# Softmax denominators in the attention loop: pair sums moved to accumulating DMAs, with the score ring, code buffer and mask slots resized

A Trainium2 kernel in raw Bass, reviewed for correctness before it was run.

## The reference

~~~python
import numpy as np
import jax
import jax.numpy as jnp
def _softmax(x, axis=-1):
    return jax.nn.softmax(x, axis=axis)
def _gelu(x):
    return jax.nn.gelu(x, approximate=True)
def _silu(x):
    return jax.nn.silu(x)
def _sigmoid(x):
    return jax.nn.sigmoid(x)
def _layernorm(x, axis=-1, eps=1e-05):
    m = jnp.mean(x, axis=axis, keepdims=True)
    v = jnp.var(x, axis=axis, keepdims=True)
    return (x - m) / jnp.sqrt(v + eps)
def _scatter_add(tgt, idx, src, axis=0):
    return tgt.at[idx].add(src)
def _segment_sum(src, seg, n):
    return jax.ops.segment_sum(src, seg, n)
kernel_name = 'mk_adj_preln_d2_adj_r2_0a3ae3'
def setup_inputs(seed: int=0):
    np.random.seed(seed)
    _w = jnp.asarray
    def _rec_inputs():
        import jax
        import jax.numpy as jnp
        _gk = jax.random.key(seed)
        x = -9.806e-05 + 1 * jax.random.normal(jax.random.fold_in(_gk, 1), (4096, 64), jnp.float32)
        _a = jax.random.bernoulli(jax.random.fold_in(_gk, 2), 0.000976562, (4096, 4096))
        _a = jnp.logical_or(_a, jnp.swapaxes(_a, -1, -2))
        _a = jnp.logical_or(_a, jnp.eye(4096, dtype=bool))
        adj = _a.astype(jnp.int32)
        return (x, adj)
    x, adj = _rec_inputs()
    def _L0_gnn_setup():
        import jax, jax.numpy as jnp
        import numpy as np
        ALPHA = 0.2
        NEG_BIG = -9000000000000000.0
        key = jax.random.key(seed)
        k1, k2, k3, k4, k5 = jax.random.split(key, 5)
        N, M, F_in, F_out = (4096, 4096, 64, 64)
        item_embs = jax.random.normal(k1, (N, F_in), dtype=jnp.float32)
        entity_embs = jax.random.normal(k2, (M, F_in), dtype=jnp.float32)
        adj = jax.random.randint(k3, (N, M), 0, 2, dtype=jnp.int32)
        W = jax.random.normal(k4, (F_in, F_out), dtype=jnp.float32)
        a = jax.random.normal(k5, (2 * F_out, 1), dtype=jnp.float32)
        return {'item_embs': item_embs, 'entity_embs': entity_embs, 'adj': adj, 'W': W, 'a': a}
    _L0_gnn_all = _L0_gnn_setup()
    _L0_gnn_in = {k: v for k, v in _L0_gnn_all.items() if k in ('entity_embs', 'W', 'a')}
    del _L0_gnn_all
    def _L1_gnn_setup():
        import jax, jax.numpy as jnp
        import numpy as np
        N = 8192
        D = 64
        key = jax.random.key(seed)
        kx, ka = jax.random.split(key)
        x = jax.random.normal(kx, (N, D), dtype=jnp.float32)
        adj = jax.random.randint(ka, (N, N), 0, 2, dtype=jnp.int32)
        return {'x': x, 'adj': adj}
    _L1_gnn_all = _L1_gnn_setup()
    _L1_gnn_in = {k: v for k, v in _L1_gnn_all.items() if k in ()}
    del _L1_gnn_all
    return {'x': x, 'adj': adj, 'L0_gnn_entity_embs': _L0_gnn_in['entity_embs'], 'L0_gnn_W': _L0_gnn_in['W'], 'L0_gnn_a': _L0_gnn_in['a']}
def reference(x, adj, L0_gnn_entity_embs, L0_gnn_W, L0_gnn_a):
    import jax
    import jax.numpy as jnp
    def _L0_gnn_ref(item_embs, entity_embs, adj, W, a):
        import jax, jax.numpy as jnp
        import numpy as np
        ALPHA = 0.2
        NEG_BIG = -9000000000000000.0
        F_out = W.shape[1]
        Wh = item_embs @ W
        We = entity_embs @ W
        a1 = a[:F_out, 0]
        a2 = a[F_out:, 0]
        scores = (Wh @ a1)[:, None] + (We @ a2)[None, :]
        e = jnp.where(scores > 0, scores, ALPHA * scores)
        e = jnp.where(adj > 0, e, NEG_BIG)
        attention = jax.nn.softmax(e, axis=1)
        entity_emb_weighted = attention @ entity_embs
        h_prime = entity_emb_weighted + item_embs
        return jax.nn.elu(h_prime)
    def _L1_gnn_ref(x, adj):
        import jax, jax.numpy as jnp
        import numpy as np
        N = 8192
        D = 64
        a = (adj == 1).astype(x.dtype)
        return jnp.matmul(a, x) + x
    h = jnp.maximum(_layernorm(x, axis=-1), 0.0)
    x = x + _L0_gnn_ref(h, L0_gnn_entity_embs, adj, L0_gnn_W, L0_gnn_a)
    h = jnp.maximum(_layernorm(x, axis=-1), 0.0)
    x = x + _L1_gnn_ref(h, adj)
    return x
_drawn_inputs = setup_inputs
def setup_inputs(seed=0):
    import zlib
    import numpy as np
    out = dict(_drawn_inputs(seed))
    spreads = {}
    factors = {}
    for name, (base, spread) in spreads.items():
        noise = np.random.default_rng([zlib.crc32(name.encode()), seed]).standard_normal(out[name].shape)
        drawn = base * np.exp(spread * noise) if base else spread * noise
        out[name] = jnp.asarray(drawn.astype(out[name].dtype))
    for name, factor in factors.items():
        out[name] = (out[name] * factor).astype(out[name].dtype)
    return out
~~~

## The kernel before

This version passed the check below.

Parts that the change does not touch are left out, as marked.

~~~python
from contextlib import ExitStack
import concourse.bass as bass
from concourse import mybir
P = 128
F32 = mybir.dt.float32
BF16 = mybir.dt.bfloat16
FP8 = mybir.dt.float8e4
I32 = mybir.dt.int32
U16 = mybir.dt.uint16
U8 = mybir.dt.uint8
I8 = mybir.dt.int8
ALU = mybir.AluOpType
ACT = mybir.ActivationFunctionType
X = mybir.AxisListType.X
ALPHA = 0.2
EPS = 1e-5
HALF = 512
SUB = HALF // P
HALVES = (1, 1, 2, 2, 2)
CHUNK = 2048
UNIT = 2 * CHUNK
SLOTS = 28
YS = 5
KC = 32
STEPS = 18
SHIFT = 13
BASE = 6
ROUND = 1.5 * 2.0 ** 23
FLOOR = 16.0
EDGE = 56
CODE = 256 - EDGE - 48
SPAN = 46.0
NONE = 128.0
STEP = 8.0
ORDER = ((1, 0), (1, 1), (0, 0), (0, 1), (2, 0), (2, 1), (2, 2), (2, 3), (3, 0), (3, 1), (3, 2), (3, 3),
         (0, 2), (0, 3), (3, 4), (3, 5), (1, 2), (1, 3),
         (0, 4), (0, 5), (1, 4), (1, 5), (2, 4), (2, 5),
         (0, 6), (0, 7), (1, 6), (1, 7), (2, 6), (2, 7), (3, 6), (3, 7))
PIECE_AT = (49, 53, 59, 63, 70, 74, 79, 83, 88, 92, 96, 100, 104, 108, 112, 116, 120, 124)
PIECES = len(PIECE_AT)
VISITS = (1, 3, 7)
OPENS = (0, 2, 4, 8, 12, 16, 22)
PART_AT = (75, 91, 123)
UNDER_WAY = 11
def graph_layers(nc, adj_t, xt, ent, w_t, a_cols, eye, out, N, M, D):
    NB = len(HALVES)
    NH = N // HALF
    NP = NH // 2
    NT = M // P
    IT = N // P
    NQ = NT // 4
    first = [sum(HALVES[:b]) for b in range(NB + 1)]
    chunk0 = [f * NQ for f in first]
    NC = chunk0[NB]
    NC_STEPS = [NT * m // 2 for m in HALVES]
    start_of = [sum(NC_STEPS[:b]) for b in range(NB + 1)]
    STEPS_ALL = start_of[NB]
    def width(b):
        return HALVES[b] * HALF
    def block_at(n):
        b = max(b for b in range(NB) if start_of[b] <= n)
        return b, n - start_of[b]
    def single(b):
        return HALVES[b] == 1
    def pair(b):
        return first[b] // 2
    def cols(b):
        return slice(first[b] % 2 * HALF, first[b] % 2 * HALF + width(b))
    def tiles(b):
        return 4 // HALVES[b]
    def block_of(q):
        return max(b for b in range(NB) if chunk0[b] <= q)
    def step_of(p):
        b = block_of(p)
        return start_of[b] + (p - chunk0[b]) * 2
    def step_past(p):
        return step_of(p) + 2
    def unit_at(b, u):
        return chunk0[b] // 2 + u
    def steps_of(U):
# ... lines 81 to 86 left out
    NU = NC // 2
    def last_piece(U):
        return max(v for v, (p, j) in enumerate(ORDER) if 2 * U in chunks_of(p, j) or 2 * U + 1 in chunks_of(p, j))
    def free_at(U):
        v = last_piece(U)
        return max(steps_of(U), PIECE_AT[v] + SUB if v < PIECES else STEPS_ALL)
    free_first = sorted(range(SLOTS), key=free_at)
    slot_of = list(range(SLOTS)) + free_first[:NU - SLOTS]
    def chunk_at(q):
        return slot_of[q // 2], q % 2 * CHUNK
    def landed_of(q):
        return slot_of[q // 2] * 2 + q % 2, 16 * (1 + (q // 2 >= SLOTS))
    def landed_at(q):
        return min(24, max(0, int(q * 1.27 - 14.2))) if q < 32 else 2 * (q - 24) + 7
    def sum_at(b, k):
        n = landed_at(chunk0[b] + (k + 1) * HALVES[b] - 1) + (b >= 3)
        return max(n, read_at(b - 1) + 2) if b >= 2 else n
    def read_at(b):
        return sum_at(b, NQ - 1) + 1
    SROWS = [None, 2, 16, 14]
    TURN = [read_at(b + 1) - start_of[b] + 1 for b in range(NB - 1)]
    LARGEST = [t + 2 for t in TURN]
    SHIFTS = LARGEST
    VROWS = [t + 1 for t in SHIFTS]
    FIN = [dict(den=1, comb=2, back=3, inv=4, bc=5, t=6, e=6, c=8, xc=9, sq=9, var=10, vs=11, hi=14, r=15, mid=15,
                lo=17)] + [
           dict(den=1, comb=None, back=None, inv=2, bc=3, t=4, e=4, c=6, xc=7, sq=7, var=8, vs=9, hi=12, r=13, mid=13,
                lo=15)] * (NP - 2)
    LONE_AT = 12
    NORM = {2: dict(dev=1, h=4), 3: dict(dev=3, h=6)}
    COLS_AT = (13, 20, 22)
    ctx = ExitStack()
    with ctx:
        def sb(name, shape, dt):
            return ctx.enter_context(nc.sbuf_tensor(name, shape, dt))
        def ps(name, shape, dt=F32):
            return ctx.enter_context(nc.psum_tensor(name, shape, dt))
        def sem(name):
            return ctx.enter_context(nc.semaphore(name))
        am = sb("am", [P, SLOTS, UNIT], FP8)
        coded = sb("coded", [P, 2, UNIT], U8)
        yp = sb("yp", [P, YS, 2 * HALF], F32)
        s8b = sb("s8b", [P, 2, 2 * HALF], F32)
        vx = sb("vx", [P, 2, 2 * HALF], U8)
        gmax = sb("gmax", [P, 2 * HALF], F32)
        xs = sb("xs", [P, NP, HALF], F32)
        h0 = sb("h0", [P, NP, HALF], F32)
        enta = sb("enta", [P, NT, D + 1], F32)
        h3 = sb("h3", [P, IT, 3 * D], BF16)
        gtab = sb("gtab", [P, NT, KC], BF16)
        num = sb("num", [P, HALF], F32)
        ta = sb("ta", [P, HALF], F32)
        tm = sb("tm", [P, HALF], F32)
        rs = sb("rs", [P, HALF], F32)
        rows = sb("rows", [P, HALF], F32)
        mats = sb("mats", [P, 5, P], F32)
        eyeb = sb("eyeb", [P, P], BF16)
        onesf = sb("onesf", [P, P], F32)
        w8 = sb("w8", [P, P], F32)
        w8s = sb("w8s", [P, 2], F32)
# ... lines 147 to 151 left out
        tcol = sb("tcol", [P, NT], F32)
        t8neg = sb("t8neg", [P, NT], F32)
        tbias = sb("tbias", [P, NT], F32)
        pw = sb("pw", [P, NT], I32)
# ... lines 156 to 178 left out
        cols32 = turn32.rearrange("p (c k) -> p c k", k=32)[:, :, 0:1]
        prod = am[:, SLOTS - 2:SLOTS].rearrange("p c n -> p (c n)").bitcast(F32).rearrange("p (t d) -> p t d", d=D)
        wt_sb = num[0:D, 0:2 * D]
        arep = num[0:D, 2 * D:2 * D + P]
# ... lines 183 to 188 left out
        def masks(v, i, s):
            p, j = ORDER[v]
            if p == 0:
                slot, at = chunk_at(chunk0[s] + j)
                at += i * HALF
            else:
                slot, at = chunk_at(chunks_of(p, j)[i // 2])
                at += i % 2 * 2 * HALF + s * HALF
            return am[:, slot, at:at + HALF]
        def diagonal(v):
            p, j = ORDER[v]
            slot, at = chunk_at(chunk0[j % 2] + j) if p == 0 else chunk_at(chunks_of(p, j)[0])
            step = HALF + P if p == 0 else 2 * HALF + P
            at += slot * UNIT + (j % 2 * HALF if p else 0)
            return am_flat[:, at:at + SUB * step].rearrange("p (i k) -> p i k", k=step)[:, :, 0:P]
        def part(k):
# ... lines 205 to 208 left out
        rowp = pa[:, 3]
        def acc2(b):
            return pb[:, (2, 1)[b % 2]]
        dens = pb[:, 0]
        def gather(v):
            p = ORDER[v][0]
            return pb[:, 3] if v <= VISITS[-1] else (pa[:, 0], pa[:, 1], pb[:, 1], pb[:, 3])[p]
        def bank_s(i):
            return (rowp, turned)[i]
# ... lines 218 to 222 left out
        def bank_c(p):
            return pa[:, 1] if p == 0 else pb[:, 3]
        ld_w = sem("ld_w")
        ld_eye = sem("ld_eye")
        ld_ent = sem("ld_ent")
        ld_x = sem("ld_x")
        landed = [sem(f"landed{k}") for k in range(2 * SLOTS)]
        out_done = sem("out_done")
        consts = sem("consts")
# ... lines 232 to 254 left out
        rstd0_ps = sem("rstd0_ps")
        h0_ready = sem("h0_ready")
        s8c_ps = sem("s8c_ps")
        s_col = sem("s_col")
        srow_ps = sem("srow_ps")
        s8_ready = sem("s8_ready")
        g_done = sem("g_done")
        gmax_ready = sem("gmax_ready")
        gt_ps = sem("gt_ps")
        um_ready = sem("um_ready")
        vb_ready = sem("vb_ready")
        vrow_ps = sem("vrow_ps")
        vx_ready = sem("vx_ready")
        lone_ready = sem("lone_ready")
        coded_ready = sem("coded_ready")
        wn_ps = sem("wn_ps")
        wn_sb = sem("wn_sb")
        wn_ready = sem("wn_ready")
        part_added = sem("part_added")
        y_made = sem("y_made")
        exp_done = sem("exp_done")
        pv_done = sem("pv_done")
        den_sb = sem("den_sb")
        num_sb = sem("num_sb")
        comb_ps = sem("comb_ps")
        inv_in = sem("inv_in")
        comb_sb = sem("comb_sb")
        inv_sb = sem("inv_sb")
        inv_ps = sem("inv_ps")
        a_ready = sem("a_ready")
        neg_ready = sem("neg_ready")
        expm_ready = sem("expm_ready")
        c_ready = sem("c_ready")
        xc_ps = sem("xc_ps")
        sq_ready = sem("sq_ready")
        var_ps = sem("var_ps")
        relu_ready = sem("relu_ready")
        var_sb = sem("var_sb")
        rstd_ready = sem("rstd_ready")
        hh_ready = sem("hh_ready")
        hn_ps = sem("hn_ps")
# ... lines 296 to 308 left out
        OWN = [v for v, (p, j) in enumerate(ORDER) if j // 2 == p]
# ... lines 310 to 313 left out
        def _(sp):
            sp.dma_start(wt_sb, w_t).then_inc(ld_w, 16)
            sp.dma_start(a_sb[:], a_cols).then_inc(ld_w, 16)
            sp.dma_start(enta[:], ent).then_inc(ld_ent, 16)
            sp.dma_start(mats[:], eye).then_inc(ld_eye, 16)
            sp.dma_start(xs[:], xt).then_inc(ld_x, 16)
            for p in range(NP):
                sp.wait_ge(out_ready, p + 1)
                sp.dma_start(out[p], yp[:, p, 0:HALF]).then_inc(out_done, 16)
            sp.wait_ge(out_done, 16 * NP)
        @block.gpsimd
        def _(pool):
            g = nc.gpsimd
            steps = [0]
            def link(ins):
                steps[0] += 1
                ins.then_inc(pool_chain, 1)
                pool.wait_ge(pool_chain, steps[0])
            def load(q):
                if q // 2 == SLOTS - 2:
                    pool.wait_ge(m2_ready, 1)
                if q >= UNDER_WAY:
                    k, n = landed_of(q - UNDER_WAY)
                    pool.wait_ge(landed[k], n)
                if q // 2 >= SLOTS:
                    U = slot_of[q // 2]
                    pool.wait_ge(coded_ready, U + 1)
                    pool.wait_ge(piece_done, last_piece(U) + 1)
                slot, at = chunk_at(q)
                pool.dma_start(am[:, slot, at:at + CHUNK], adj_t[q]).then_inc(landed[landed_of(q)[0]], 16)
            g.iota(krow, [[1, KC]], base=0, channel_multiplier=0,
                   allow_small_or_imprecise_dtypes=True).then_inc(consts, 1)
# ... lines 346 to 348 left out
            g.tensor_scalar(wk[:], wk[:], float(STEPS), 0.0, ALU.mult, ALU.add).then_inc(consts, 1)
            g.memset(onesf[:], 1.0).then_inc(consts, 1)
            g.memset(half[:], 0.5).then_inc(consts, 1)
            g.memset(mhalf[:], -0.5).then_inc(consts, 1)
            pool.wait_ge(consts, 5)
            for q in range(4):
                load(q)
            pool.wait_ge(w1_sb, 1)
            g.tensor_tensor(w8[:], onesf[:], w1c[:].to_broadcast([P, P]), ALU.mult).then_inc(w8_ready, 1)
            pool.wait_ge(wn_sb, 1)
            link(g.tensor_tensor(wn[:], wn[:], half[:], ALU.pow))
            g.tensor_scalar(wn[:], wn[:], 1.001 * D ** 0.5, 0.0, ALU.mult, ALU.add).then_inc(wn_ready, 1)
            pool.wait_ge(ld_eye, 16)
            link(g.tensor_tensor(w8s[:], w1c[:].to_broadcast([P, 2]), mean2, ALU.mult))
            g.tensor_scalar(w8s[:], w8s[:], float(D), 0.0, ALU.mult, ALU.add).then_inc(w8_ready, 1)
            def deviations_first(p):
                pool.wait_ge(var0_sb, p + 1)
                link(g.tensor_scalar(rstd0[:, p], rstd0[:, p], 1.0, EPS, ALU.mult, ALU.add))
                g.tensor_tensor(rstd0[:, p], rstd0[:, p], mhalf[:], ALU.pow).then_inc(sd_ready, 1)
# ... lines 368 to 374 left out
            deviations_first(3)
            pool.wait_ge(esum_sb, 1)
            def third(k, dst):
                return g.tensor_tensor(dst, esp[:, 0], eyef[:, k:k + 1].to_broadcast([P, D + 1]), ALU.mult)
# ... lines 379 to 388 left out
            link(g.tensor_copy(esp[:, 0], esum[:, 0]))
            link(third(2, esum[:, 1]))
            g.tensor_tensor(esp[:, 1], esp[:, 1], esum[:, 1], ALU.add).then_inc(esp_ready, 1)
            def deviations(b):
                pool.wait_ge(var_sb, b + 1)
                link(g.tensor_scalar(rstd[:], rstd[:], 1.0, EPS, ALU.mult, ALU.add))
                g.tensor_tensor(rstd[:], rstd[:], mhalf[:], ALU.pow).then_inc(rstd_ready, 1)
            def own(w):
                p, j = ORDER[w]
                pool.wait_ge(eyeb_ready, 1)
                pool.wait_ge(coded_ready, chunks_of(p, j)[j % 2 if p == 0 else 0] // 2 + 1)
                e = diagonal(w)
                g.tensor_tensor(e, e, eyeb[:].unsqueeze(1).to_broadcast([P, SUB, P]), ALU.add,
                                saturate=False).then_inc(own_ready, 1)
            def load_step(q):
                if q // 2 < SLOTS:
                    return max(0, int((q - 24) * 1.4))
                return free_at(slot_of[q // 2])
            q = 24
            for n in range(STEPS_ALL):
                b, jt = block_at(n)
                while q < NC and load_step(q) <= n:
                    load(q)
                    q += 1
                if b >= 2 and jt == FIN[b - 2]["vs"] + 1:
                    deviations(b - 2)
                for w in OWN:
                    if w < PIECES and n == own_at(w):
                        own(w)
            for w in OWN[4:6]:
                own(w)
            deviations(NP - 1)
            for w in OWN[6:]:
                own(w)
        @block.scalar
        def _(act):
            sc = nc.scalar
            act.wait_ge(wrow_ps, 1)
            sc.copy(wrow, turned[:, 0:D]).then_inc(wrow_sb, 1)
            sc.activation(w1c[:], turned[:, D:D + 1], ACT.Copy, scale=1 - ALPHA).then_inc(w1_sb, 1)
# ... lines 429 to 441 left out
            def v_rows(b, h):
                i = h - first[b]
                act.wait_ge(vrow_ps, h + 1)
                if b >= 3 and i == 0:
                    act.wait_ge(coded_ready, chunk0[b - 1] // 2)
                    act.wait_ge(lone_ready, b - 1)
                at = h % 2 * HALF
                sc.copy(vx[:, pair(b) % 2, at:at + HALF], bank_s(i)).then_inc(vx_ready, 1)
            def sums_out(b):
                act.wait_ge(pv_done, start_of[b + 1])
                if single(b):
                    if b == 0:
                        act.wait_ge(esp_ready, 1)
                    sc.copy((tm, rs)[b][:], dens).then_inc(den_sb, 2)
                    sc.copy((ta, num)[b][:], acc2(b)).then_inc(num_sb, 2)
                    return
                p = pair(b)
                act.wait_ge(inv_ps, p)
                act.wait_ge(a_ready, p)
                act.wait_ge(h_ready, p)
                sc.copy(inv, dens[D:P, :]).then_inc(den_sb, 1)
                sc.copy(rs[D:P], dens[0:D, :]).then_inc(den_sb, 1)
                sc.copy(num[:], acc2(b)).then_inc(num_sb, 2)
            def combined():
                act.wait_ge(comb_ps, 1)
# ... lines 467 to 576 left out
        def _(dve):
# ... lines 578 to 583 left out
            def normed(p):
                dve.wait_ge(rstd0_ps, p + 1)
                dve.wait_ge(x0_relu, p + 1)
                v.tensor_tensor(h0[:, p], h0[:, p], bank_n(p), ALU.mult).then_inc(h0_ready, 1)
            dve.wait_ge(ld_w, 32)
            v.tensor_copy(arep, a_sb[:, 1:2].to_broadcast([D, P])).then_inc(arep_ready, 1)
            dve.wait_ge(wrow_sb, 1)
            dve.wait_ge(ld_ent, 16)
            link(v.tensor_tensor(prod, enta[:, :, 0:D], wrow.unsqueeze(1).to_broadcast([P, NT, D]), ALU.mult))
            link(v.tensor_reduce(tcol[:], prod, X, ALU.add))
            v.tensor_reduce(m2[:, 0:1], tcol[:], X, ALU.max)
# ... lines 595 to 632 left out
            link(v.tensor_scalar(lim[:, 8:9], delta[:, 1:2], -1.0, None, ALU.mult))
            v.tensor_scalar(t8neg[:], tcol[:], ALPHA - 1.0, delta[:, 1:2], ALU.mult, ALU.mult)
            v.tensor_scalar(tbias[:], tcol[:], lim[:, 10:11], None, ALU.add).then_inc(tb_ready, 1)
            def read_sums(b):
                W = width(b)
# ... lines 638 to 650 left out
            def shifts(b):
                s = HALVES[b] * SUB
                dve.wait_ge(um_ready, first[b + 1])
                dve.wait_ge(s_col, 1 if pair(b) == 0 else 2)
                link(v.tensor_scalar(vq[:, 0, 0:s], um[:, 0:s], lim[:, 5:6], lim[:, 7:8], ALU.mult, ALU.add))
                link(v.tensor_tensor(vq[:, 1, 0:s], vq[:, 0, 0:s], s8c[:, first[b] * SUB:first[b + 1] * SUB], ALU.add))
                link(v.scalar_tensor_tensor(out=vq[:, 2, 0:s], in0=vq[:, 0, 0:s], scalar=ALPHA, in1=vq[:, 1, 0:s],
                                            op0=ALU.mult, op1=ALU.max))
                link(v.tensor_scalar(vq[:, 1, 0:s], vq[:, 2, 0:s], lim[:, 8:9], lim[:, 11:12], ALU.mult, ALU.add))
                link(v.scalar_tensor_tensor(out=vq[:, 0, 0:s], in0=um[:, 0:s], scalar=STEPS / 2.0, in1=vq[:, 1, 0:s],
                                            op0=ALU.is_ge, op1=ALU.mult))
                if b >= 1:
                    dve.wait_ge(vrow_ps, first[b])
                v.tensor_scalar(vb[:, 0:s], vq[:, 0, 0:s], NONE, None, ALU.add).then_inc(vb_ready, 1)
            def put_codes(b, u):
                U = unit_at(b, u)
                if u == 0:
                    dve.wait_ge(vx_ready, first[b + 1])
                t = 2 * tiles(b)
                v.tensor_tensor(coded[:, U % 2].bitcast(U16).rearrange("p (t i) -> p t i", t=t),
                                am[:, slot_of[U]].bitcast(U16).rearrange("p (t i) -> p t i", t=t),
                                vx[:, pair(b) % 2, cols(b)].bitcast(U16).unsqueeze(1).to_broadcast(
                                    [P, t, width(b) // 2]), ALU.add).then_inc(coded_ready, 1)
            def lone_rows(b):
                dve.wait_ge(vx_ready, first[b + 1])
                if b >= 2:
                    dve.wait_ge(pv_done, start_of[b - 1] + LONE_AT + 2)
                v.tensor_scalar(lone[:, cols(b)], vx[0:3, pair(b) % 2, cols(b)], NONE, None,
                                ALU.is_equal).then_inc(lone_ready, 1)
            def inverses(b):
                if b == 0:
                    dve.wait_ge(inv_in, 1)
                else:
                    dve.wait_ge(den_sb, 2 * (b + 2))
                    link(v.tensor_tensor(inv, inv, rs[D:P], ALU.add))
                link(v.transpose(turn32, inv))
                link(v.reciprocal(cols32, cols32))
                v.transpose(inv, turn32).then_inc(inv_sb, 1)
            def weighted(b):
                dve.wait_ge(inv_ps, b + 1)
                if b == 0:
                    dve.wait_ge(comb_sb, 1)
                else:
                    dve.wait_ge(num_sb, 2 * (b + 2))
                    dve.wait_ge(hn_ps, b)
# ... lines 696 to 721 left out
                dve.wait_ge(xc_ps, unit_of(2 * p + 1))
                v.tensor_tensor(xs[:, p], xs[:, p], part(k), ALU.add).then_inc(part_added, 1)
            normed(0)
            normed(1)
            dve.wait_ge(eyeb_ready, 1)
            read_sums(0)
            largest(0, 0)
            shifts(0)
            put_codes(0, 0)
            lone_rows(0)
            for n in range(STEPS_ALL):
                b, jt = block_at(n)
                W = width(b)
                c = jt // 2
                if jt == 0:
                    dve.wait_ge(s8_ready, 2 * (pair(b) + 1))
                if jt % SUB == 0:
                    dve.wait_ge(coded_ready, unit_at(b, c // 2) + 1)
                if n >= YS:
                    dve.wait_ge(pv_done, n - YS + 1)
                m = 2 // HALVES[b]
                for r in range(m):
                    at = jt * m + r
                    e = jt % SUB * 2 * HALF + r * HALF
                    y = v.scalar_tensor_tensor(out=yp[:, n % YS, r * HALF:r * HALF + W], in0=s8b[:, pair(b) % 2, cols(b)],
                                               scalar=t8neg[:, at:at + 1], in1=coded[:, unit_at(b, c // 2) % 2, e:e + W].bitcast(I8),
                                               op0=ALU.max, op1=ALU.add)
                y.then_inc(y_made, 1)
                if jt % SUB == SUB - 1 and c + 1 < HALVES[b] * NQ:
                    put_codes(b, c // 2 + 1)
                if b >= 2:
                    f = FIN[b - 2]
                    if jt == f["inv"]:
                        inverses(b - 2)
                    if jt == f["t"]:
                        weighted(b - 2)
                    if jt == f["c"]:
                        rows_on(b - 2)
                    if jt == f["r"]:
                        rests(b - 2)
                    if jt == f["lo"]:
                        lasts(b - 2)
                for k, at in enumerate(PART_AT):
                    if n == at:
                        add_part(k)
# ... lines 767 to 786 left out
            for p in range(NP):
                dve.wait_ge(piece_done, 26 + 2 * p)
                v.scalar_tensor_tensor(out=yp[:, p, 0:HALF], in0=gather(24 + 2 * p), scalar=-1.0, in1=xs[:, p],
                                       op0=ALU.add, op1=ALU.add).then_inc(out_ready, 1)
        @block.tensor
        def _(pe):
# ... lines 793 to 798 left out
            def variance(p):
# ... lines 800 to 804 left out
                for c in range(SUB):
                    at = (p * SUB + c) * 2
                    mm = t.matmul(rowp[:, at:at + 2], sq0[:, p, c * P:(c + 1) * P], mean2, start=True, stop=True)
                mm.then_inc(var0_ps, 1)
            def deviation(p):
                pe.wait_ge(sd_ready, p + 1)
                pe.wait_ge(x0_relu, p + 1)
                for c in range(SUB):
                    for s in range(2):
                        k = s * SUB + c
                        mm = t.matmul(bank_n(p)[s * D:(s + 1) * D, c * P:(c + 1) * P],
                                      rstd0[:, p, k:k + 1].to_broadcast([P, D]), eyef,
                                      start=True, stop=True, tile_position=(0, s * D))
                mm.then_inc(rstd0_ps, 1)
            def s_rows(p):
                pe.wait_ge(h0_ready, p + 1)
                pe.wait_ge(w8_ready, 2)
                if p == 0:
                    pe.wait_ge(var0_sb, 2)
                    pe.wait_ge(gtab_ready, 1)
                else:
                    pe.wait_ge(vx_ready, 2 * p)
                    pe.wait_ge(s8_ready, 2 * p)
# ... lines 828 to 833 left out
            def s_cols(p):
                pe.wait_ge(h0_ready, 1 if p == 0 else NP)
                for c in range(SUB):
                    at = (p * SUB + c) * 2
                    mm = t.matmul(bank_c(p)[:, at:at + 2], h0[:, p, c * P:(c + 1) * P], w8s[:], start=True, stop=True)
                mm.then_inc(s8c_ps, 1)
            def biggest(b, k):
                m, T, W = HALVES[b], tiles(b), width(b)
                for q in range(chunk0[b] + k * m, chunk0[b] + (k + 1) * m):
                    pe.wait_ge(landed[landed_of(q)[0]], landed_of(q)[1])
                if b == 1 and k == 0:
                    pe.wait_ge(s_col, 1)
                if b >= 2 and k == 0:
                    pe.wait_ge(gmax_ready, b)
                for i in range(m):
                    for g in range(4):
                        jt = 4 * k + g
                        slot, at = chunk_at(chunk0[b] + jt // T)
                        at += jt % T * W + i * HALF
                        mm = t.matmul(pa[g * KC:(g + 1) * KC, first[b] % 2 + i], gtab[:, jt],
                                      am[:, slot, at:at + HALF],
                                      start=(k == 0), stop=(k == NQ - 1), tile_position=(0, g * KC))
                mm.then_inc(g_done, 1)
            def turn(b, h):
                i = h - first[b]
# ... lines 859 to 862 left out
                for c in range(SUB):
                    mm = t.transpose(bank_t(i)[:, c * P:(c + 1) * P],
                                     gmax[:, i * HALF + c * P:i * HALF + (c + 1) * P], eyef)
                mm.then_inc(gt_ps, 1)
            def v_rows(b, h):
                i = h - first[b]
# ... lines 869 to 871 left out
                if b == 1:
                    pe.wait_ge(vx_ready, 1)
                    pe.wait_ge(var0_sb, NP)
                for c in range(SUB):
                    k = i * SUB + c
                    mm = t.matmul(bank_s(i)[:, c * P:(c + 1) * P], vb[:, k:k + 1].to_broadcast([P, P]), eyeb[:],
                                  start=True, stop=True)
                mm.then_inc(vrow_ps, 1)
            def lone_rows(b):
                pe.wait_ge(esp_ready, 1)
                pe.wait_ge(lone_ready, b + 1)
                r = lone[:, cols(b)].rearrange("p (s i) -> p s i", i=HALF)
                for i in range(HALVES[b]):
                    t.matmul(acc2(b)[i * D:(i + 1) * D, :], esp[0:3, 1, 0:D], r[:, i], start=False, stop=False,
                             tile_position=(0, i * D))
                for i in range(HALVES[b]):
                    t.matmul(dens[i * 32:i * 32 + 1, :], esp[0:3, 1, D:D + 1], r[:, i], start=False, stop=False,
                             tile_position=(0, i * 32))
            def combined():
                pe.wait_ge(den_sb, 4)
                pe.wait_ge(vx_ready, first[3])
                for s in range(2):
                    at = D + 32 * s
                    mm = t.matmul(turned[at:at + 32], four, (tm, rs)[s][:], start=True, stop=True, tile_position=(0, at))
                mm.then_inc(comb_ps, 1)
                pe.wait_ge(num_sb, 4)
                pe.wait_ge(s_col, 2)
                for s in range(2):
                    mm = t.matmul(pb[s * D:(s + 1) * D, 3], both, (ta, num)[s][:], start=True, stop=True,
                                  tile_position=(0, s * D))
                mm.then_inc(comb_ps, 1)
            def spread(b):
                pe.wait_ge(inv_sb, b + 1)
                if b + 1 < NP:
                    pe.wait_ge(vx_ready, 2 * (b + 2))
                else:
                    pe.wait_ge(hh_ready, b)
                t.matmul(turned, pick[D:P], inv, start=True, stop=True).then_inc(inv_ps, 1)
# ... lines 910 to 912 left out
            def variance_again(b):
                pe.wait_ge(sq_ready, b + 1)
                pe.wait_ge(relu_ready, b + 1)
                for c in range(SUB):
                    mm = t.matmul(rowp[:, 2 * c:2 * c + 2], tm[:, c * P:(c + 1) * P], mean2, start=True, stop=True)
                mm.then_inc(var_ps, 1)
                for c in range(SUB):
                    mm = t.transpose(turned[:, c * P:(c + 1) * P], ta[:, c * P:(c + 1) * P], eyef)
                mm.then_inc(hn_ps, 1)
            def neighbours(v, i):
                p, j = ORDER[v]
                jt = j * SUB + i
                if i == 0:
# ... lines 926 to 928 left out
                    if v in OWN:
                        pe.wait_ge(own_ready, OWN.index(v) + 1)
                    if v == 0:
                        pe.wait_ge(s_col, 2)
                    elif v - 1 in VISITS:
                        pe.wait_ge(part_ready, VISITS.index(v - 1) + 1)
                    if v == 12:
                        pe.wait_ge(gmax_ready, NB)
                    if v == 22:
                        pe.wait_ge(num_sb, 2 * (NB - 1))
                for k in range(3):
                    for s in range(2):
                        mm = t.matmul(gather(v)[s * D:(s + 1) * D, :], h3[:, jt, k * D:(k + 1) * D],
                                      masks(v, i, s),
                                      start=(v in OPENS and i == 0 and k == 0),
                                      stop=((v in VISITS or j == NH - 1) and i == SUB - 1 and k == 2),
                                      tile_position=(0, s * D))
                if i == SUB - 1:
                    mm.then_inc(piece_done, 1)
            def column_sums(places):
                for k in places:
                    mm = t.matmul(esums, onesf[:], enta[:, 4 * k:4 * k + 4].rearrange("p t d -> p (t d)"),
                                  start=(k == 0), stop=(k == NT // 4 - 1))
                if NT // 4 - 1 in places:
                    mm.then_inc(esum_ps, 1)
            def centred_first(p):
                if p == 3:
# ... lines 956 to 963 left out
            pe.wait_ge(consts, 5)
            t.matmul(turned[:, 3 * P:3 * P + 2], onesf[0:2, :], d2[:], start=True, stop=True).then_inc(lim_ps, 1)
            pe.wait_ge(ld_x, 16)
            centred_first(0)
# ... lines 968 to 994 left out
            for n in range(STEPS_ALL):
                b, jt = block_at(n)
                for b2 in range(1, NB):
                    for k in range(3 if b2 == 1 else 0, NQ):
                        if sum_at(b2, k) == n:
                            biggest(b2, k)
# ... lines 1001 to 1006 left out
                    if jt == f["xc"]:
                        centred(b - 2)
                    if jt == f["var"]:
                        variance_again(b - 2)
                if b + 1 < NB:
                    if b >= 1 and jt == SROWS[b]:
                        s_rows(b)
                    for h in range(first[b + 1], first[b + 2]):
                        if jt == TURN[b]:
                            turn(b + 1, h)
                        if jt == VROWS[b]:
                            v_rows(b + 1, h)
                pe.wait_ge(exp_done, n + 1)
                if jt == 0 and b >= 2:
                    pe.wait_ge(num_sb, 2 * (b - 1))
                final = n + 1 == start_of[b + 1]
                for s in range(2):
                    at = 2 * jt + s if single(b) else jt
                    t.matmul(acc2(b)[s * D:(s + 1) * D, :], enta[:, at, 0:D],
                             yp[:, n % YS, s * HALF:(s + 1) * HALF],
                             start=(jt == 0), stop=final, tile_position=(0, s * D))
                for p, f in NORM.items():
                    if n == f["dev"]:
                        deviation(p)
                if n in COLS_AT:
                    s_cols(1 + COLS_AT.index(n))
                for v, at in enumerate(PIECE_AT):
                    if at <= n < at + SUB:
                        neighbours(v, n - at)
                if jt % 2 == 1:
                    if jt == 1:
                        if b >= 1:
                            pe.wait_ge(den_sb, 2 * b)
                        else:
                            pe.wait_ge(h0_ready, 2)
                    for r in range(2):
                        for s in range(2):
                            at = r * D + s * 32
                            mm = t.matmul(dens[at:at + 32, :], onesf[:, 0:32],
                                          yp[:, (n - 1 + r) % YS, s * HALF:(s + 1) * HALF],
                                          start=(jt == 1), stop=final, tile_position=(0, at))
                    mm.then_inc(pv_done, 2)
                if jt == LONE_AT:
                    lone_rows(b)
            def pieces(tiles_of):
                for k in tiles_of:
                    neighbours(PIECES + k // SUB, k % SUB)
            pieces(range(0, 6))
            spread(NP - 1)
            pieces(range(6, 13))
            centred(NP - 1)
            pieces(range(13, 15))
            variance_again(NP - 1)
            pieces(range(15, (len(ORDER) - PIECES) * SUB))
def kernel(x, adj, L0_gnn_entity_embs, L0_gnn_W, L0_gnn_a):
    import numpy as np
    import concourse.bacc as bacc
    from concourse.bass_utils import run_bass_kernel_spmd
    N, D = x.shape
    M = adj.shape[1]
    NT, NP = M // P, N // HALF // 2
# ... lines 1068 to 1092 left out
    }
    nc = bacc.Bacc("TRN2", target_bir_lowering=False, num_devices=1)
    ins = {k: nc.dram_tensor(k, v.shape, mybir.dt.from_np(v.dtype), kind="ExternalInput").ap()
           for k, v in arrays.items()}
    out = nc.dram_tensor("out", (NP, P, HALF), F32, kind="ExternalOutput").ap()
# ... lines 1098 to 1102 left out
~~~

## The change

From step 48 on, the exponentials of two neighbouring steps are summed inside SBUF by an accumulating DMA. TensorE then runs its ones-matmuls for the denominators on two summed tiles per group of four steps instead of on four. Groups that close a block keep the direct form, so the block's sums are complete at its last step. The score ring grows from five to seven slots to cover the DMA's latency, paid for by one adjacency slot and by keeping one code buffer instead of two.

~~~diff
--- before.py
+++ after.py
@@ -18,10 +18,12 @@
 SUB = HALF // P
 HALVES = (1, 1, 2, 2, 2)
 CHUNK = 2048
 UNIT = 2 * CHUNK
-SLOTS = 28
-YS = 5
+SLOTS = 27
+YS = 7
+ADD_FROM = 48
+LAG = 3
 KC = 32
 STEPS = 18
 SHIFT = 13
 BASE = 6
@@ -56,8 +58,15 @@
     start_of = [sum(NC_STEPS[:b]) for b in range(NB + 1)]
     STEPS_ALL = start_of[NB]
     def width(b):
         return HALVES[b] * HALF
+    def closes(g):
+        return 4 * g + 4 in start_of
+    ADDED = [g for g in range(STEPS_ALL // 4) if 4 * g >= ADD_FROM and not closes(g)]
+    def sum_of(n):
+        return 2 * ADDED.index(n // 4) + n % 4 // 2
+    def added_by(k):
+        return k % 2, 16 * (k // 2 + 1)
     def block_at(n):
         b = max(b for b in range(NB) if start_of[b] <= n)
         return b, n - start_of[b]
     def single(b):
@@ -123,9 +132,9 @@
             return ctx.enter_context(nc.psum_tensor(name, shape, dt))
         def sem(name):
             return ctx.enter_context(nc.semaphore(name))
         am = sb("am", [P, SLOTS, UNIT], FP8)
-        coded = sb("coded", [P, 2, UNIT], U8)
+        coded = sb("coded", [P, UNIT], U8)
         yp = sb("yp", [P, YS, 2 * HALF], F32)
         s8b = sb("s8b", [P, 2, 2 * HALF], F32)
         vx = sb("vx", [P, 2, 2 * HALF], U8)
         gmax = sb("gmax", [P, 2 * HALF], F32)
@@ -273,8 +282,10 @@
         part_added = sem("part_added")
         y_made = sem("y_made")
         exp_done = sem("exp_done")
         pv_done = sem("pv_done")
+        y_read = sem("y_read")
+        added = [sem(f"added{k}") for k in range(2)]
         den_sb = sem("den_sb")
         num_sb = sem("num_sb")
         comb_ps = sem("comb_ps")
         inv_in = sem("inv_in")
@@ -403,11 +414,19 @@
             def load_step(q):
                 if q // 2 < SLOTS:
                     return max(0, int((q - 24) * 1.4))
                 return free_at(slot_of[q // 2])
+            def add_up(n):
+                k = sum_of(n)
+                pool.wait_ge(y_read, k + 1)
+                if k >= 2:
+                    pool.wait_ge(added[k % 2], 16 * (k // 2))
+                pool.dma_start(yp[:, n % YS], yp[:, (n - 1) % YS], accum_op=ALU.add).then_inc(added[k % 2], 16)
             q = 24
             for n in range(STEPS_ALL):
                 b, jt = block_at(n)
+                if n // 4 in ADDED and n % 2 == 1:
+                    add_up(n)
                 while q < NC and load_step(q) <= n:
                     load(q)
                     q += 1
                 if b >= 2 and jt == FIN[b - 2]["vs"] + 1:
@@ -666,9 +685,9 @@
                 U = unit_at(b, u)
                 if u == 0:
                     dve.wait_ge(vx_ready, first[b + 1])
                 t = 2 * tiles(b)
-                v.tensor_tensor(coded[:, U % 2].bitcast(U16).rearrange("p (t i) -> p t i", t=t),
+                v.tensor_tensor(coded[:].bitcast(U16).rearrange("p (t i) -> p t i", t=t),
                                 am[:, slot_of[U]].bitcast(U16).rearrange("p (t i) -> p t i", t=t),
                                 vx[:, pair(b) % 2, cols(b)].bitcast(U16).unsqueeze(1).to_broadcast(
                                     [P, t, width(b) // 2]), ALU.add).then_inc(coded_ready, 1)
             def lone_rows(b):
@@ -736,16 +755,19 @@
                 if jt == 0:
                     dve.wait_ge(s8_ready, 2 * (pair(b) + 1))
                 if jt % SUB == 0:
                     dve.wait_ge(coded_ready, unit_at(b, c // 2) + 1)
-                if n >= YS:
+                if n >= YS and (n - YS) // 4 in ADDED and (n - YS) % 2 == 0:
+                    k, full = added_by(sum_of(n - YS))
+                    dve.wait_ge(added[k], full)
+                elif n >= YS:
                     dve.wait_ge(pv_done, n - YS + 1)
                 m = 2 // HALVES[b]
                 for r in range(m):
                     at = jt * m + r
                     e = jt % SUB * 2 * HALF + r * HALF
                     y = v.scalar_tensor_tensor(out=yp[:, n % YS, r * HALF:r * HALF + W], in0=s8b[:, pair(b) % 2, cols(b)],
-                                               scalar=t8neg[:, at:at + 1], in1=coded[:, unit_at(b, c // 2) % 2, e:e + W].bitcast(I8),
+                                               scalar=t8neg[:, at:at + 1], in1=coded[:, e:e + W].bitcast(I8),
                                                op0=ALU.max, op1=ALU.add)
                 y.then_inc(y_made, 1)
                 if jt % SUB == SUB - 1 and c + 1 < HALVES[b] * NQ:
                     put_codes(b, c // 2 + 1)
@@ -886,8 +908,22 @@
                              tile_position=(0, i * D))
                 for i in range(HALVES[b]):
                     t.matmul(dens[i * 32:i * 32 + 1, :], esp[0:3, 1, D:D + 1], r[:, i], start=False, stop=False,
                              tile_position=(0, i * 32))
+            def denominators(b, of, opens, final, done):
+                if opens:
+                    if b >= 1:
+                        pe.wait_ge(den_sb, 2 * b)
+                    else:
+                        pe.wait_ge(h0_ready, 2)
+                for i, n in enumerate(of):
+                    r = i % 2
+                    for s in range(2):
+                        at = r * D + s * 32
+                        mm = t.matmul(dens[at:at + 32, :], onesf[:, 0:32], yp[:, n % YS, s * HALF:(s + 1) * HALF],
+                                      start=(opens and i < 2), stop=(final and i >= len(of) - 2),
+                                      tile_position=(0, at))
+                mm.then_inc(pv_done, done)
             def combined():
                 pe.wait_ge(den_sb, 4)
                 pe.wait_ge(vx_ready, first[3])
                 for s in range(2):
@@ -1021,32 +1057,30 @@
                     pe.wait_ge(num_sb, 2 * (b - 1))
                 final = n + 1 == start_of[b + 1]
                 for s in range(2):
                     at = 2 * jt + s if single(b) else jt
-                    t.matmul(acc2(b)[s * D:(s + 1) * D, :], enta[:, at, 0:D],
-                             yp[:, n % YS, s * HALF:(s + 1) * HALF],
-                             start=(jt == 0), stop=final, tile_position=(0, s * D))
+                    mm = t.matmul(acc2(b)[s * D:(s + 1) * D, :], enta[:, at, 0:D],
+                                  yp[:, n % YS, s * HALF:(s + 1) * HALF],
+                                  start=(jt == 0), stop=final, tile_position=(0, s * D))
+                if n // 4 in ADDED and n % 2 == 1:
+                    mm.then_inc(y_read, 1)
                 for p, f in NORM.items():
                     if n == f["dev"]:
                         deviation(p)
                 if n in COLS_AT:
                     s_cols(1 + COLS_AT.index(n))
                 for v, at in enumerate(PIECE_AT):
                     if at <= n < at + SUB:
                         neighbours(v, n - at)
-                if jt % 2 == 1:
-                    if jt == 1:
-                        if b >= 1:
-                            pe.wait_ge(den_sb, 2 * b)
-                        else:
-                            pe.wait_ge(h0_ready, 2)
-                    for r in range(2):
-                        for s in range(2):
-                            at = r * D + s * 32
-                            mm = t.matmul(dens[at:at + 32, :], onesf[:, 0:32],
-                                          yp[:, (n - 1 + r) % YS, s * HALF:(s + 1) * HALF],
-                                          start=(jt == 1), stop=final, tile_position=(0, at))
-                    mm.then_inc(pv_done, 2)
+                if n // 4 not in ADDED and (n % 4 == 3 if n >= ADD_FROM else n % 2 == 1):
+                    since = n - 3 if n >= ADD_FROM else n - 1
+                    denominators(b, range(since, n + 1), since == start_of[b], final, n + 1 - since)
+                if n % 4 == LAG - 1 and n // 4 - 1 in ADDED:
+                    g = n // 4 - 1
+                    for i in (1, 3):
+                        k, full = added_by(sum_of(4 * g + i))
+                        pe.wait_ge(added[k], full)
+                    denominators(b, (4 * g + 1, 4 * g + 3), 4 * g == start_of[b], False, 4)
                 if jt == LONE_AT:
                     lone_rows(b)
             def pieces(tiles_of):
                 for k in tiles_of:
~~~

## The check

The check is the build for the chip, then a run in the instruction-level simulator with its race detector on. The run must end, and the outputs must be finite and agree with the reference within bounds. The ways it can end:

A. it passes
B. a data race: two accesses to the same memory (SBUF, PSUM or DRAM) that nothing orders, a PSUM bank conflict among them
C. a semaphore race: a wait that different increments can meet, or an increment or clear that is not ordered with a wait and can change what the wait sees
D. deadlock or hang: instructions wait on each other for ever, whether the build finds the cycle, the simulator stops, or the run times out
E. NaN or inf turns up in an output or on the way
F. wrong values: finite, but they differ from the reference by more than the check allows
G. a read of memory that was never written or still holds another tile's data, or an access out of bounds
H. the build refuses the kernel: no space, an operand or instruction that the hardware rules do not allow, or a check of the builder such as low-precision accumulation
I. the chip stops the program with an error

## The review, before the run

Numbers used: `start_of` = [0,16,32,64,96,128]. `ADDED` = groups 12–14, 16–22 and 24–30, so there are 17 groups and 34 sums. Groups 15, 23 and 31 close a block and stay direct.

**Accumulating DMA against other users of `yp`.** The DMA reads slot n-1 and rewrites slot n.
- It waits `y_read >= k + 1`. That increment sits on the last value matmul of odd step n, and TensorE had waited `exp_done` first. ScalarE's exp and both value reads are therefore ordered before the DMA.
- TensorE reads the sums only after waiting both `added` semaphores.
- VectorE rewrites an even slot after `added`. It rewrites an odd slot after `pv_done`, which follows the denominator matmul.
- Accumulation is on the GpSimd queue, as the Trainium skill's DMA page requires. It is fp32 to fp32 with no cast.

**`added` counts.** First-pair sums use `added[0]` and second-pair sums use `added[1]`. A DMA is issued only after `16 * (k // 2)` on its own semaphore. Two DMAs never share one in flight, and no threshold can be met by the wrong transfer.

**`pv_done`.** It rises by 2 up to 48. Group 12 lands at step 54 (52), group 13 at 58 (56), group 14 at 62 (60) and closing group 15 at 63 (64). Block 3 runs from step 70 (68) to 94 (92) and 95 (96). Block 4 ends at 126 (124) and 127 (128). The order is monotone and the total is 128, as `sums_out` expects.

**Ring slack.** An odd tile 4g+1 is released at TensorE step 4g+6 and needed by VectorE at 4g+8. Tile 4g+3 is needed at 4g+10. Direct group 60–63 is released at 63 and first needed at 67. No cycle appears.

**`dens` bank.** Blocks 3 and 4 now open at steps 70 and 102, behind `den_sb`. `lone_rows` follows at 76 and 108 with `start=False`. Both entries of the opening pair set `start`, covering four distinct quadrants. VectorE's `lone` guard for block 4 needs `pv_done` 78, now met at step 82, still after the read at 76.

**GpSimd order.** The queue is now tied to TensorE's steps.
- Units 27–31 reuse slots 8, 9, 0, 4 and 16, at steps 53, 57, 67, 67 and 74.
- `biggest(4, k)` needs them at 70, 74, 78, 82 and 86.
- Each reload waits on a piece that ended one step or more earlier.
- Slot 16's last piece is v=4, done at step 73. `coded_ready` covers the coding read.
- `deviations` at pool steps 74 and 106 depends on variances from steps 72 and 104.
- `own_at` is not shown. A value no later than the piece's own step is safe, because `y_read` precedes the pieces in TensorE order.

**Space.** `am` loses 4096 bytes per partition, `coded` loses 4096 and `yp` gains 8192, so the net is zero. `prod` follows `SLOTS - 2`, as does the `m2_ready` guard. Semaphores rise by one net.

**Output reuse of `yp`.** Slots 0–3 are rewritten after `piece_done >= 26`. TensorE reaches that after the whole loop, including its waits on the last sums.

**Single `coded` buffer.** This is the least trusted place. `put_codes` overwrites the buffer directly after the last `y` of the unit that reads it, with no wait between. Both run on VectorE, so this is write-after-read in program order on one in-order engine. The next read waits `coded_ready`, which closes the read-after-write. The remaining doubts are whether the race detector accepts a bare same-engine write-after-read, and where the unshown call for the next block's unit 0 sits. A call before the last step of a block would now overwrite live codes. The in-block calls all sit after the last read, which suggests the same placement for that one.

**Numerics.** An fp32 pair sum only reorders a sum of positive terms.

Chances: A 0.68, B 0.11, C 0.02, D 0.06, E 0.01, F 0.06, G 0.02, H 0.03, I 0.01.

Forecast: A.

## The result

The version failed with a data race.

~~~text
RaceCondition: Single-core race (core 0)
WRITE(coded) without proper synchronization with prior op READ(coded) which is DVE instruction #52, but this WRITE is only synchronized with DVE instructions through #50.
Prior Instruction I-1009 : DVE TensorScalarPtr wait:S[coded_ready]>=1 out=[dt.float32@yp_set:[[7168, 128], [1, 512]]] in=[dt.float32@s8b_set:[[2048, 128], [1, 512]], dt.float32@t8neg_set:[[32, 128], [1, 1]], dt.int8@coded_set:[[4096, 128], [1, 512]]] op0=AluOpType.max reverse0=False op1=AluOpType.add reverse1=False apply_transpose=False is_tensor_scalar_addr=False is_scalar_tensor_tensor=True is_tensor_tensor_scan=False negate_second_output=False 
Current Instruction I-1017 : DVE TensorTensor out=[dt.uint16@coded_set:[[2048, 128], [1, 2048]]] in=[dt.uint16@am_set+2048:[[55296, 128], [1, 2048]], dt.uint16@vx_set:[[1024, 128], [0, 8], [1, 256]]] op=AluOpType.add  update:S[coded_ready]++1
~~~

## The repair

A later version passed the same check. Against the failing version:

~~~diff
--- before.py
+++ after.py
@@ -680,18 +680,20 @@
                                             op0=ALU.is_ge, op1=ALU.mult))
                 if b >= 1:
                     dve.wait_ge(vrow_ps, first[b])
                 v.tensor_scalar(vb[:, 0:s], vq[:, 0, 0:s], NONE, None, ALU.add).then_inc(vb_ready, 1)
             def put_codes(b, u):
                 U = unit_at(b, u)
                 if u == 0:
                     dve.wait_ge(vx_ready, first[b + 1])
                 t = 2 * tiles(b)
+                if U:
+                    dve.wait_ge(y_made, steps_of(U))
                 v.tensor_tensor(coded[:].bitcast(U16).rearrange("p (t i) -> p t i", t=t),
                                 am[:, slot_of[U]].bitcast(U16).rearrange("p (t i) -> p t i", t=t),
                                 vx[:, pair(b) % 2, cols(b)].bitcast(U16).unsqueeze(1).to_broadcast(
                                     [P, t, width(b) // 2]), ALU.add).then_inc(coded_ready, 1)
             def lone_rows(b):
                 dve.wait_ge(vx_ready, first[b + 1])
                 if b >= 2:
                     dve.wait_ge(pv_done, start_of[b - 1] + LONE_AT + 2)
                 v.tensor_scalar(lone[:, cols(b)], vx[0:3, pair(b) % 2, cols(b)], NONE, None,
~~~

## Why

**Where it is.** The change turned `coded = sb("coded", [P, 2, UNIT], U8)` into `coded = sb("coded", [P, UNIT], U8)`, and `put_codes` now writes `coded[:]` instead of `coded[:, U % 2]`. Each unit's codes therefore overwrite the bytes that VectorE has just read for the unit before. No wait was added between the reads and that write.

**Which trip the tool names.** The prior instruction waits `S[coded_ready]>=1` writes `yp`, and reads `s8b`, `t8neg` and `coded`, all at offset 0. That is the first `scalar_tensor_tensor` of n = 0, r = 0.

The current instruction writes all 2048 uint16 elements of `coded` from `am_set+2048`. An offset of 2048 uint16 elements is 4096 bytes, which is mask slot 1, so this is `put_codes(0, 1)` with U = 1. It is issued after n = 3. Block 0 has m = 2, so steps 0 to 3 hold eight reads. I-1009 to I-1017 leaves room for exactly those eight before the write.

**Why the order is not proved.** The write prints no wait. Its only wait in code, `vx_ready`, is under `if u == 0`, and here u is 1. The last self-wait VectorE passed is `dve.wait_ge(coded_ready, unit_at(b, c // 2) + 1)` at n = 0, which covers `put_codes(0, 0)`. Counting back from read #52, `lone_rows(0)` is #51 and `put_codes(0, 0)` is #50. That agrees with "only synchronized with DVE instructions through #50", though the printed numbers are the only check on this count. No ring wait helps, because it needs `n >= YS` with YS = 7.

**Why the old version passed.** With two buffers, the first overwrite of a half was unit 2, issued after n = 7. At n = 4 VectorE had waited `coded_ready >= 2`, posted by `put_codes(0, 1)`, which it issues after the reads of steps 0 to 3. The tool's "through #50" treats a wait on one VectorE instruction as covering the earlier ones too, so by that count this self-wait already ordered them. The ring gave a second path. At n = 7, with YS = 5, VectorE had waited `pv_done >= 3`. `pv_done` rose by 2, so that meant 4, posted at TensorE's step 3. TensorE had by then passed `exp_done >= 4`. ScalarE's wait on `y_made` is in lines left out; if it goes step by step, the reads of steps 0 to 3 were complete through it too. The second buffer gave both paths time to form.

With one buffer both are too late at every call printed in the loop, not only the first. After n = 4U+3 the self-wait `coded_ready >= U + 1`, passed at n = 4U, covers only what was issued before the unit's reads, and the ring waits reach at most step 4U-1. Keeping YS = 5 would not have saved the first overwrite, since its ring waits begin at n = 5 and the write follows n = 3.

**The repair.** `if U:` and `dve.wait_ge(y_made, steps_of(U))` make VectorE wait for its own reads before the write. `y_made` rises once per step, on the step's last read. The body of `steps_of` is left out, but the passing run leaves little room. A value above 4U would wait on reads that come later on the same engine, and a lower one would leave reads uncovered. The value is therefore 4U, the end of the previous unit. U = 0 has no earlier reader. Because the wait sits inside `put_codes`, it also covers the calls that open later blocks.

The wait puts a real completion edge where none existed, so it orders the accesses and does not merely hide the report. It is the whole repair. The accumulating DMAs, the `added` and `y_read` counts, the seven-slot ring and the 27 mask slots are unchanged and passed with it.

## On a chip

Not settled: no skill page measures a write-after-read between two VectorE instructions with no wait, only a read-after-write, which the Trainium skill's VectorE page reports as stale without a semaphore. From the code, `put_codes` fills the buffer from byte 0 upward while the last read before it covers the final 512 bytes (1024 in the blocks of two halves), so an actual overwrite looks unlikely, but that is reasoning and not run.

## The review in hindsight

The review called the single `coded` buffer the least trusted place and described the exact access pair, but forecast A with B at 0.11. The step that went wrong is the weight put on "Both run on VectorE, so this is write-after-read in program order on one in-order engine." That is true of the order of issue, but it does not show that the reads had completed. The review listed "whether the race detector accepts a bare same-engine write-after-read" as a remaining doubt and left it open.

The missing work was to ask which wait VectorE had passed, before `put_codes(0, 1)`, that proves the reads of n = 0 to 3 finished. The printed code answers: `coded_ready >= 1` reaches only as far as the earlier write, and no ring wait exists before n = 7. Asking the same of the old version finds `coded_ready >= 2` at n = 4 and `pv_done >= 3` at n = 7, and so shows that the second buffer had carried the ordering. The kernel's own `coded_ready` self-wait and its `link` calls also show that, where one instruction uses another's result on the same engine, it does not lean on program order.

The checks of the accumulating DMAs, semaphore counts and space agree with the passing repair, which left those lines alone.

## What to carry to other kernels

When a double buffer becomes a single one, find the wait that used to prove the old reads complete and recompute which step it reaches at the new, earlier overwrite. Ordering that came from a self-wait on the other buffer's fill, or indirectly through other engines, can arrive too late. An overwrite such as `put_codes` here, by a compute instruction that writes the buffer without reading it, on the same engine as its readers, still needs a completion edge under this race detector. Look for a semaphore that the last reader already increments, and check that the value waited for is reached only after every read of the old data.
